# A change to a kernel

A Trainium2 kernel in raw Bass. Each change is traced through the code before it is run; then its result is given, and at the end why.

## The inputs

From the reference program:

~~~python
kernel_name = 'mk_xattn_ffn_d2_seqx_r8_3b5448'
~~~

The reference program's inputs, by name, type and shape:

~~~text
x: float32 [4, 256, 512]
ctx_4096: float32 [4, 1601, 512]
L0_xattn_Wq_d: float32 [512, 64]
L0_xattn_W_qk: float32 [64, 512]
L0_xattn_Wkv_d: float32 [512, 32]
L0_xattn_Wv_u: float32 [32, 512]
L0_ffn_weight_q: int32 [512, 512]
L0_ffn_scale: float32 [512, 4]
L0_ffn_zero_point: float32 [512, 4]
L0_ffn_bias: float32 [512]
L1_xattn_Wq: float32 [1536, 512]
L1_xattn_Wk: float32 [384, 512]
L1_xattn_Wv: float32 [384, 512]
L1_xattn_Wo: float32 [512, 1536]
L1_ffn_W: float32 [512, 512]
L1_ffn_b: float32 [512]
L1_ffn_A: float32 [512, 32]
L1_ffn_Bmat: float32 [32, 512]
L1_ffn_LiMEs: float32 [8, 32]
~~~

## The kernel

This version passes the check below. Parts that the changes do not touch are left out, as marked.

~~~python
from contextlib import ExitStack
import concourse.bass as bass
from concourse import mybir
F32 = mybir.dt.float32
F32R = mybir.dt.float32r
I32 = mybir.dt.int32
ALU = mybir.AluOpType
ACT = mybir.ActivationFunctionType
AX = mybir.AxisListType.X
ds = bass.ds
P = 128
BANK = 512
B, T, D = 4, 256, 512
NC = 1601
DC = D // P
TT = T // P
EPS = 1e-5
H0, HD0, LQ = 16, 32, 64
# ... lines 19 to 22 left out
NG = H0 // G
GC = G * T
QT = GC // P
R, NE = 32, 8
WK = KV1 * HD1
WV = WK + HD0
L1 = T
NK = T + NC
KT0, KT1 = -(-NC // P), -(-NK // P)
# ... lines 32 to 37 left out
class Chain:
    def __init__(self, engine, sem, per, b=0):
        self.engine, self.sem, self.n = engine, sem, 0
        self.base = b * per + ONE if per else 0
    def mark(self, ins):
        self.n += 1
        ins.then_inc(self.sem, 1)
    def link(self, ins):
        self.mark(ins)
        self.engine.wait_ge(self.sem, self.base + self.n)
def norm_stats(dve, chain, x, st, mv, between=lambda: None):
# ... lines 49 to 54 left out
def norm_root(engine, chain, mv, v, t, u, y, pause=lambda: None):
# ... lines 56 to 76 left out
def norm_apply(dve, chain, out, x, mv, y, between=lambda: None):
# ... lines 78 to 84 left out
def layernorm(dve, chain, out, x, st, mv, v, t, u, y, pause=lambda: None, between=lambda: None):
# ... lines 86 to 93 left out
def build(nc, A, out):
# ... lines 95 to 98 left out
    cv_scr = nc.dram_tensor("cv_scr", (B, P, KT0, HD0), F32, kind="Internal").ap()
# ... lines 100 to 103 left out
    with ExitStack() as ctx:
        def sb(name, shape, dt=F32):
            return ctx.enter_context(nc.sbuf_tensor(name, shape, dt))
        ident = sb("ident", [P, P])
        negid = sb("negid", [QT, QT])
        ps = ctx.enter_context(nc.psum_tensor("ps", [P, 8 * BANK], F32))
        ln = {n: sb(f"ln_{n}", s) for n, s in
              (("st", [P, TT, 6]), ("mv", [P, TT, 2]), ("v", [P, TT]), ("t", [P, TT]), ("u", [P, TT]), ("y", [P, TT]))}
        w1T = sb("w1T", [P, DC, D])
        home = [sb(f"home{i}", [P, n], F32R) for i, n in enumerate((NK + 1, 2 * GC, NK + 1))]
        key0 = sb("key0", [HD1 + QT, NK + 1], F32R)
        stored = {n: ctx.enter_context(nc.semaphore(n)) for n in
# ... lines 116 to 132 left out
def context_products(nc, A, ident, negid, ps, ln, home, key0, stored, wkvh, wkvl, wqh, wql, w0T, w1T, bias0, wqd, wvu, wqk, cq, cql, ast0,
                     k_scr, v_scr, cst_scr, cv_scr, wo_scr):
    SIZES = [3 * P, 3 * P, 3 * P, NC - 9 * P]
    TILES = [3, 3, 3, 4]
    NP = len(SIZES)
    N = B * NP
# ... lines 139 to 147 left out
    with ExitStack() as ctx:
        def sb(name, shape, dt=F32):
            return ctx.enter_context(nc.sbuf_tensor(name, shape, dt))
        def sem(name):
            return ctx.enter_context(nc.semaphore(name))
# ... lines 153 to 158 left out
        cn = sb("cn", [P, 2, 4, C0])
# ... lines 160 to 177 left out
        product = sem("group_product")
        w_small, xa_in, xa_done, step_a = sem("w_small_loaded"), sem("xa0_in"), sem("xa0_ready"), sem("dve_step0")
# ... lines 180 to 184 left out
        c_st = [stored[f"c_stored{i}"] for i in range(2)]
        o_st = [sem(f"wo_stored{i}") for i in range(2)]
        block = ctx.enter_context(nc.Block())
        def bank(i, n=BANK):
            return ps[:, i * BANK:i * BANK + n]
# ... lines 190 to 232 left out
        at, count = {}, {"act": 0, "dve": 0}
# ... lines 234 to 242 left out
        def read(g):
            return done[last_reader(g)], at[g][1]
        def rows_in(n, t):
            return min(P, SIZES[n % NP] - t * P)
# ... lines 247 to 255 left out
        def _(sp):
# ... lines 257 to 271 left out
            def load(n):
                b, p = divmod(n, NP)
# ... lines 274 to 276 left out
                sp.dma_start(cnat[:, n % 2, 0:3, :], A["ctx_4096"][b, r0:r0 + 3 * P].rearrange("(a p) d -> p a d", p=P))\
                    .then_inc(ctx_in[n % 2], 16)
                if TILES[p] == 4:
                    if n >= NP:
                        sp.wait_ge(tp, DC * (n - NP + 1))
                    sp.dma_start(ctail[0:rows_in(n, 3), :], A["ctx_4096"][b, r0 + 3 * P:NC])\
# ... lines 283 to 295 stand in the diff
                    sp.dma_start(w0i[:, :, :], A["L0_ffn_weight_q"].rearrange("(a p) i -> p a i", p=P)).then_inc(w_0, 16)
                    sp.dma_start(w0s[:, :, :], A["L0_ffn_scale"].rearrange("(a p) i -> p a i", p=P)).then_inc(w_0, 16)
                    sp.dma_start(w0z[:, :, :], A["L0_ffn_zero_point"].rearrange("(a p) i -> p a i", p=P)).then_inc(w_0, 16)
                elif n == 2:
                    sp.dma_start(wqd[:, :, :], A["L0_xattn_Wq_d"].rearrange("(c p) n -> p c n", p=P)).then_inc(w_small, 16)
                elif n == 6:
                    sp.wait_ge(cs_st, 16 * NP)
                    sp.dma_start(key0[0:HD1, 0:NC].bitcast(F32), cst_scr[0]).then_inc(key_in, 16)
                elif n == 7:
                    sp.wait_ge(w_deq, DC)
                    sp.dma_start(bias0[:, :], A["L0_ffn_bias"].rearrange("(a n) -> a n", a=1).to_broadcast([P, D]))\
                        .then_inc(w_small, 16)
                    sp.wait_ge(*turned(("w", TURNS.rindex("0"))))
                    for half in range(2):
                        for r in range(3):
                            sp.dma_start(wqk_in[half * LQ:(half + 1) * LQ, :, r * HD0:(r + 1) * HD0],
                                         A["L0_xattn_W_qk"].rearrange("l (h e) -> l h e", e=HD0)).then_inc(w_qk, 16)
                elif n == 4:
                    sp.wait_ge(const, 5)
                    for h in range(2):
                        for c in range(2):
                            sp.dma_start(wvu[64 * h:64 * h + HD0, c:2 * NG:2, h, 0:HD0], up[:, h, :, c, :])\
                                .then_inc(w_small, 16)
# ... lines 319 to 325 left out
            for n in range(N):
# ... lines 327 to 330 left out
                for j in range(KB):
                    r0 = L1 + p * 3 * P
                    sp.wait_ge(*read(("k", n, j)))
# ... lines 334 to 337 left out
                if n == 8:
                    sp.wait_ge(wqk_lo, 1)
                    sp.dma_start(xa[:, :, :], A["x"][0].rearrange("(t p) d -> p t d", p=P)).then_inc(xa_in, 16)
                for w in weights_of(n + 1):
                    load_w(w)
                for t in range(TILES[p]):
                    sp.wait_ge(*read(("v", n, t)))
                    for w in weights_of(n)[t:t + 1]:
                        kind, i = turn_of(w)
                        if kind == "o":
                            r, kv = divmod(i, KV1)
                            sp.wait_ge(*read(("w", w)))
# ... lines 350 to 364 left out
        def _(pool):
# ... lines 366 to 381 left out
        def _(pe):
            def open_bank(g):
                n = at[g][0]
                if n >= 4:
                    pe.wait_ge(*read(order[n - 4]))
                return bank_of(g)
            def turn(n):
# ... lines 389 to 391 left out
                pe.wait_ge(ctx_in[s], 16 * sum(1 + (TILES[m % NP] == 4) for m in range(s, n + 1, 2)))
# ... lines 393 to 427 left out
            def values_of(n, t):
# ... lines 429 to 438 left out
                mm.then_inc(product, 1)
            def turn_c(n):
                out = open_bank(("c", n))
                for t in range(TILES[n % NP]):
                    pe.wait_ge(*read(("v", n, t)))
# ... lines 444 to 446 left out
                mm.then_inc(product, 1)
            def turn_x(half):
# ... lines 449 to 454 left out
                mm.then_inc(product, 1)
            def latent_queries():
                out = open_bank(("cq",))
                pe.wait_ge(*read(("x", 1)))
                pe.wait_ge(w_small, 16 * 6)
# ... lines 460 to 463 left out
                mm.then_inc(product, 1)
            def latent_keys(hp):
                out = open_bank(("a", hp))
                if hp == 0:
                    pe.wait_ge(*read(("cq",)))
# ... lines 469 to 471 left out
                mm.then_inc(product, 1)
            def first_max(i):
                out = open_bank(("m", i))
                if i == 0:
                    pe.wait_ge(const, 12)
                    pe.wait_ge(key_in, 16)
                    pe.wait_ge(*read(("a", 1)))
                j, (k0, _, k) = i // KC, cuts[i % KC]
                pe.matmul(out[:, 0:k], ast0[0:HD1, j * P:(j + 1) * P], key0[0:HD1, k0:k0 + k], start=True, stop=True)\
                    .then_inc(product, 1)
            def first_row():
                out = open_bank(("row",))
                pe.wait_ge(mx_done, 1)
                pe.transpose(out[0:QT, 0:P], mx[:, :], ident[:, :]).then_inc(product, 1)
# ... lines 486 to 511 left out
        def _(act):
            act.dma_start(wd[:, :, :], A["L0_xattn_Wkv_d"].rearrange("(c p) n -> p c n", p=P)).then_inc(w_d, 16)
            def piece_hi(n):
                k = SIZES[n % NP]
                if n >= 2:
                    act.wait_ge(*turned(("v", n - 2, TILES[n % NP - 2] - 1)))
                for half in range(2):
                    act.wait_ge(tp, DC * n + 2 * half + 2)
                    src = ps[:, 2 * half * BANK:(2 * half + 2) * BANK].rearrange("p (c m) -> p c m", c=2)
                    act.copy(xh[n % 2][:, 2 * half:2 * half + 2, 0:k], src[:, :, 0:k]).then_inc(xh_done, 1)
            def weight(w):
# ... lines 523 to 527 left out
                if kind == "0":
                    act.copy(w0T[:, :, i * P:(i + 1) * P], src).then_inc(done["act"], 1)
                elif kind == "o":
                    if i >= 2:
                        act.wait_ge(o_st[i % 2], 32 * (i // 2))
                    act.copy(wo_out[:, i % 2, 0, :], bank_of(("w", w))[0:HD1, :]).then_inc(w_hi, 1)
                elif kind == "q":
                    act.copy(wqh[:, :, i * P:(i + 1) * P], src).then_inc(w_hi, 1)
                else:
                    c0 = i * P if kind == "k" else WK + HD0 + i * P
                    act.copy(wkvh[:, :, c0:c0 + P], src).then_inc(w_hi, 1)
            def keys_hi(n, j):
# ... lines 540 to 542 left out
                act.copy(kst[j][:, 0, 0:SIZES[n % NP]], bank_of(("k", n, j))[:, 0:SIZES[n % NP]]).then_inc(k_hi, 1)
            def values_hi(n, t):
                m = rows_in(n, t)
# ... lines 546 to 548 left out
                act.copy(vst[0:m, 0, t, :], bank_of(("v", n, t))[0:m, HD0:WV]).then_inc(v_hi, 1)
            def c_copy(n):
                act.wait_ge(*turned(("c", n)))
# ... lines 552 to 557 stand in the diff
                        weight(g[1])
                        if g[1] == 0:
                            piece_hi(0)
                            act.wait_ge(w_d, 16)
                            act.copy(wkvh[:, :, WK:WK + HD0], wd[:, :, :]).then_inc(wd_hi, 1)
                    elif g[0] == "k":
                        keys_hi(n, g[2])
                        if g[2] == 1 and n + 1 < N:
# ... lines 566 to 573 left out
                    elif g[0] == "cq":
                        act.wait_ge(*turned(g))
                        act.copy(cq[:, :], bank_of(g)[:, 0:T]).then_inc(cq_hi, 1)
                    elif g[0] == "a":
# ... lines 578 to 581 left out
                        act.copy(ast0[0:HD1, g[1] * BANK:(g[1] + 1) * BANK], bank_of(g)[0:HD1, :]).then_inc(a_hi, 1)
                    elif g[0] == "c":
                        c_copy(g[1])
                    if g == ("k", 8, 1):
                        act.wait_ge(w_qk, 16 * 6)
                        act.copy(wqk[:, :, :], wqk_in).then_inc(wqk_hi, 1)
        @block.vector
        def _(dve):
# ... lines 590 to 604 left out
            def weight(w):
# ... lines 606 to 609 left out
                if kind == "1":
                    dve.wait_ge(*turned(("w", w)))
                    dve.tensor_copy(w1T[:, :, i * P:(i + 1) * P], src).then_inc(done["dve"], 1)
                    return
                dve.wait_ge(w_hi, split_weights(w))
                if kind == "o":
                    dve.tensor_tensor(wo_out[:, i % 2, 1, :], bank_of(("w", w))[0:HD1, :], wo_out[:, i % 2, 0, :],
                                      ALU.subtract).then_inc(done["dve"], 1)
                else:
                    c0 = {"k": i * P, "v": WK + HD0 + i * P, "q": i * P}[kind]
                    hi, lo = (wqh, wql) if kind == "q" else (wkvh, wkvl)
                    dve.tensor_tensor(lo[:, :, c0:c0 + P], src, hi[:, :, c0:c0 + P], ALU.subtract).then_inc(done["dve"], 1)
# ... lines 622 to 626 left out
            def values_lo(n, t):
# ... lines 628 to 630 left out
                if t == 0 and n >= 2:
                    dve.wait_ge(c_st[n % 2], c_stored(n - 2))
# ... lines 633 to 640 left out
            def group(n, g):
                if g[0] == "w":
                    weight(g[1])
                    if g[1] == 0:
                        piece_lo(0)
                        dve.wait_ge(wd_hi, 1)
                        dve.tensor_tensor(wkvl[:, :, WK:WK + HD0], wd[:, :, :], wkvh[:, :, WK:WK + HD0],
                                          ALU.subtract).then_inc(wd_lo, 1)
# ... lines 649 to 656 left out
                elif g[0] == "cq":
                    dve.wait_ge(cq_hi, 1)
                    dve.tensor_tensor(cql[:, :], bank_of(g)[0:LQ, 0:T], cq[0:LQ, :], ALU.subtract).then_inc(done["dve"], 1)
                elif g[0] == "a":
                    lo = ast0[2 * HD0:3 * HD0, g[1] * BANK:(g[1] + 1) * BANK]
                    dve.wait_ge(a_hi, g[1] + 1)
                    dve.tensor_tensor(lo, bank_of(g)[2 * HD0:3 * HD0, :], lo, ALU.subtract).then_inc(done["dve"], 1)
# ... lines 664 to 688 left out
def latent_attention_and_ffn(nc, A, ident, negid, ps, ln, home, key0, stored, wkvh, wkvl, wqh, wql, w0T, bias0, wqd, wvu, wqk, cq, cql, ast0,
                             cst_scr, cv_scr, q_scr, k_scr, v_scr, x_scr):
    S = B * NG
    KT = KT0
# ... lines 693 to 702 left out
    OB, M0, RB, SB = 3, 4, 4, 3
    HW = HD0 + 1
    with ExitStack() as ctx:
        def sb(name, shape, dt=F32):
            return ctx.enter_context(nc.sbuf_tensor(name, shape, dt))
        def sem(name):
            return ctx.enter_context(nc.semaphore(name))
        x = sb("x", [P, 2, TT, D])
        xn = sb("xn", [P, TT, D])
# ... lines 712 to 734 left out
        product = sem("ring_product")
# ... lines 736 to 741 left out
        def bank(i, n=BANK):
            return ps[:, i * BANK:i * BANK + n]
# ... lines 744 to 752 left out
        def beside(s):
            b, g = divmod(s, NG)
            e, f = b - 1, b + 1
            extra, tail = {LEAD + 2: [("raise", s - 1)]} if s else {5 * i + 4: [("a", 0, 4 + i)] for i in range(4)}, []
            if g == 0 and e >= 0:
                extra |= {20: [("xt", e, 0, 0)], 21: [("xt", e, 0, 1)], 23: [("a", b, 4)], 25: [("a", b, 5)],
                          27: [("a", b, 6)], 29: [("a", b, 7)]}
                tail = [("ffn", e, 0), ("ffn", e, 1)]
            if g == 1 and e >= 0:
                extra |= {18: [("xt", e, 1, 0)], 19: [("xt", e, 1, 1)], 23: [("q", e, 0)], 28: [("q", e, 1)]}
                tail = [("q", e, 2)]
            if g == 2 and e >= 0:
                extra |= {12: [("q", e, 3)], 17: [("q", e, 4)]}
                tail = [("q", e, 5)] if e < B - 2 else []
            if g == 2 and f < B:
                extra |= {20: [("xat", f, 0)], 21: [("xat", f, 1)], 24: [("cq", f)], 27: [("a", f, 0)], 30: [("a", f, 1)]}
            if g == 3 and 0 <= e < B - 2:
                extra |= {21: [("q", e, 6)], 27: [("q", e, 7)]}
                tail = [("q", e, 8), ("q", e, 9)]
            if g == 3 and f < B:
                extra |= {12: [("a", f, 2)], 16: [("a", f, 3)]}
            main, ahead = [], maxima(s + 2, 0, LEAD)
            for i in range(LEAD if s else 0, NI):
                main += extra.get(i, []) + maxima(s + 1, i, i + 1)
            return main, [("row", s + 1)] + ahead[:LEAD // 2], tail + ahead[LEAD // 2:]
# ... lines 778 to 814 left out
        at, order, count = {}, [], {"act": 0, "dve": 0}
# ... lines 816 to 823 left out
        def read(g):
            return (row_read, g[1]) if g[0] == "row" else (done[last_reader(g)], at[g][1])
# ... lines 826 to 830 left out
        def _(sp):
# ... lines 832 to 889 left out
        def _(pool):
# ... lines 891 to 919 left out
        def _(pe):
# ... lines 921 to 974 left out
            def ring_item(g):
# ... lines 976 to 978 left out
                if g[0] == "max":
                    _, s, i = g
                    (b, grp), (j, ch) = divmod(s, NG), divmod(i, len(cuts))
                    k0, _, k = cuts[ch] if s < S else next_cuts[ch]
# ... lines 983 to 1048 left out
        def _(act):
# ... lines 1050 to 1063 left out
            def ring_item(g):
                if g[0] not in ("xat", "cq", "a", "xt", "q") or g[0] == "xt" and g[2:] == (0, 1):
                    return
                src = bank_of(g)
                act.wait_ge(*turned(g))
                if g[0] == "xat":
                    act.copy(xaT[:, 2 * g[2]:2 * g[2] + 2, :], src.rearrange("p (c m) -> p c m", c=2)).then_inc(done["act"], 1)
                elif g[0] == "cq":
                    act.copy(cq[:, :], src[:, 0:T]).then_inc(cq_hi, 1)
                elif g[0] == "a":
                    act.copy(ast[g[2] // 4][0:HD1, g[2] % 4 * BANK:(g[2] % 4 + 1) * BANK], src[0:HD1, :]).then_inc(ahi, 1)
                elif g[0] == "xt":
                    dst = (xth if g[2] else xT)[:, 2 * g[3]:2 * g[3] + 2, :]
                    act.copy(dst, src.rearrange("p (c m) -> p c m", c=2)).then_inc(xth_done if g[2] else done["act"], 1)
                else:
                    _, e, u = g
                    if qkv_free(e, u):
                        act.wait_ge(q_st[u % 2], qkv_free(e, u))
                    act.copy(qst[:, u % 2, 0, 0:width(u)].bitcast(F32R), src[:, 0:width(u)]).then_inc(qhi, 1)
# ... lines 1083 to 1094 left out
        def _(dve):
            wait_context_stored(dve)
            chain_a, chain = Chain(dve, step_a, 0), Chain(dve, step_f, 0)
# ... lines 1098 to 1107 left out
            def end_norm():
                _, n, x_rows, out, chain_of, ready = waiting.pop()
# ... lines 1110 to 1120 left out
            def attended(s, src):
# ... lines 1122 to 1133 left out
                dve.wait_ge(*read(("raise", s)))
                dve.wait_ge(step_f, chain.n)
# ... lines 1136 to 1139 left out
                dve.wait_ge(step_f, chain.n)
            def ring_item(g):
# ... lines 1142 to 1144 left out
                if g[0] == "max":
                    _, s, i = g
# ... lines 1147 to 1152 left out
                    if i == NI - 1:
                        dve.wait_ge(*read(g))
# ... lines 1155 to 1170 left out
                elif g[0] == "cq":
                    dve.wait_ge(cq_hi, g[1])
                    dve.tensor_tensor(cql[:, :], src[0:LQ, 0:T], cq[0:LQ, :], ALU.subtract).then_inc(done["dve"], 1)
                elif g[0] == "a":
                    lo = ast[g[2] // 4][2 * HD0:3 * HD0, g[2] % 4 * BANK:(g[2] % 4 + 1) * BANK]
                    dve.wait_ge(ahi, 8 * g[1] + g[2] - 3)
                    dve.tensor_tensor(lo, src[2 * HD0:3 * HD0, :], lo, ALU.subtract).then_inc(done["dve"], 1)
                elif g[0] == "xt":
# ... lines 1179 to 1182 left out
                    else:
                        dve.wait_ge(xth_done, 2 * g[1] + g[3] + 1)
                        dve.tensor_tensor(xtl[:, cols, :], src.rearrange("p (c m) -> p c m", c=2), xth[:, cols, :],
                                          ALU.subtract).then_inc(done["dve"], 1)
                elif g[0] == "ffn":
                    _, e, t = g
                    xs = x[:, e % 2, t, :]
                    dve.wait_ge(*turned(g))
                    dve.tensor_tensor(xs, src, xs, ALU.add).then_inc(done["dve"], 1)
                    dve.wait_ge(*read(g))
# ... lines 1193 to 1195 left out
                else:
                    _, e, u = g
# ... lines 1198 to 1201 left out
            for g in to_read:
                ring_item(g)
# ... lines 1204 to 1207 left out
def grouped_attention(nc, A, ident, negid, ps, ln, home, key0, stored, q_scr, k_scr, v_scr, x_scr, wo_scr, sum_scr, o_scr, w1T, out):
    S = B * KV1
    KT = KT1
    keys = [P] * (KT - 1) + [NK - (KT - 1) * P]
    cuts = widths(NK, 4)
    NI = QT * len(cuts)
# ... lines 1214 to 1219 stand in the diff
    OWN = ("invert", "normal", "low")
    with ExitStack() as ctx:
        def sb(name, shape, dt=F32):
            return ctx.enter_context(nc.sbuf_tensor(name, shape, dt))
        def sem(name):
            return ctx.enter_context(nc.semaphore(name))
# ... lines 1226 to 1240 left out
        pf = sb("pf", [P, 2, BANK])
        xTs = sb("xT1", [P, 2, DC, T])
        x = sb("x1", [P, B, TT, D])
        xn = sb("xn1", [P, TT, D])
        o = sb("o1", [P, GC])
        oh = sb("o1h", [HD1, GC], F32R)
        ol = sb("o1l", [HD1, GC], F32R)
# ... lines 1248 to 1262 stand in the diff
        sc = sb("sc", [2, 4])
        dg = sb("dg", [2, 2])
        scl = sb("scl", [P, 2])
        lg = sb("lg", [P, B, NE])
        pb = sb("pb", [P, B, NE])
        top = sb("top", [P, B, NE])
        wt = sb("wt", [P, B, NE])
        r4 = sb("r4", [P, B])
        wT = sb("wT", [NE, B * P])
        sums = sb("sums", [QT, P])
        w_small, const = sem("w_small1"), sem("const1")
# ... lines 1274 to 1279 left out
        on_done, osh_done, osl_done = sem("o_normal"), sem("o_stacked_hi"), sem("o_stacked_lo")
        ring_mm, ring_done, mxr_done = sem("ring_product"), sem("ring_read"), sem("max_ready1")
        row_mm, row_done = sem("max_turned1"), sem("max_row1")
# ... lines 1283 to 1290 stand in the diff
        OB, M0, RB, SB = 3, 5, 3, 3
        def bank(i, n=BANK):
            return ps[:, i * BANK:i * BANK + n]
# ... lines 1294 to 1296 left out
        def beside(s):
            maxima = [("max", s + 1, i) for i in range(NI)] if s + 1 < S else []
            if s == 0:
                return [None] * 12 + maxima
            if s == S:
                return [("h", *LATE[0]), ("sum", s - 1, 0)] + [("out", s - 1, i) for i in range(TT * G)]
            e = (s - 1) // KV1 - 1 if s % KV1 == 1 else -1
            later = [("turn", e, 0), ("turn", e, 1), ("h", e, 0), ("h", e, 1), ("z", e, 0), ("h8", e, 0), ("dl", e, 0)] \
                if e >= 0 else [None] * 7
            later = [None if item and item[0] == "h" and item[1:] in LATE else item for item in later]
            most = maxima or [None] * NI
            own = [(kind, s - 1, 0) for kind in ("invert", "normal", "low")]
            order = most[:11] + own[:1] + most[11:13] + later[:2] + most[13:17] + [None] + most[17:19] + own[1:2] + [None] + \
                later[2:3] + most[19:22] + [None] + most[22:24] + later[3:4] + most[24:26] + later[4:6] + most[26:28] + \
                later[6:] + [None, None] + own[2:]
            for i in range(NO):
                order += [("stacked", s - 1, i)] + most[28 + 2 * i:30 + 2 * i]
# ... lines 1314 to 1320 stand in the diff
        for s in range(S + 1):
            for item in beside(s) + (last_batch() if s == S else []):
                if item and item[0] not in OWN:
                    ring[item] = len(ring)
        def xT_of(e):
            return xTs[:, e % 2, :, :] if e < B - 1 else orec[:, :].rearrange("p (c m) -> p c m", c=DC)
        def read(kind, a, i):
            return ring_done, ring[kind, a, i] + 1
# ... lines 1329 to 1331 left out
        def _(sp):
# ... lines 1333 to 1360 left out
                sp.dma_start(x[:, b, :, :].rearrange("p a d -> p (a d)"), x_scr[b]).then_inc(x_in, 16)
            wait_latents_stored(sp)
            load_v(0, 0, FIRST, v0_in)
# ... lines 1364 to 1377 stand in the diff
            load_q(1, 1)
            load_values(1)
            load_k(2, 0)
# ... lines 1381 to 1384 left out
            for s in range(S):
                if 0 < s < S - 1:
# ... lines 1387 to 1398 left out
            for n in range(B * TT):
                b, t = divmod(n, TT)
# ... lines 1401 to 1404 left out
        def _(pool):
            wait_latents_stored(pool)
            ready = Chain(pool, const, 0)
            ready.link(pool.memset(vh[:, :, :, HD1:HD1 + 1].bitcast(F32), 1.0))
# ... lines 1409 to 1415 stand in the diff
                    cols = slice(half * BANK, (half + 1) * BANK)
# ... lines 1417 to 1422 stand in the diff
                n = ring[kind, a, i]
                at = bank(M0 + n % RB)
                if n >= RB:
                    pe.wait_ge(ring_done, n - RB + 1)
                if kind == "max":
# ... lines 1428 to 1433 left out
                    k0, _, k = cuts[ch]
# ... lines 1435 to 1460 left out
                elif kind == "turn":
                    if i == 0:
                        pe.wait_ge(n_done, a + 1)
                    for c in range(2):
                        for t in range(TT):
                            mm = pe.transpose(at[:, c * T + t * P:c * T + (t + 1) * P],
                                              xn[:, t, (2 * i + c) * P:(2 * i + c + 1) * P], ident[:, :])
                elif kind == "h":
                    if i == 0:
                        pe.wait_ge(*read("turn", a, 1))
                    for c in range(DC):
# ... lines 1472 to 1486 stand in the diff
                pe.transpose(bank(M0)[0:QT, 0:P], mx[:, :], ident[:, :]).then_inc(row_mm, 1)
            def scores(s, kt, fill):
                n = s * KT + kt
# ... lines 1490 to 1505 left out
            def values(s, kt, fill):
# ... lines 1507 to 1515 left out
                for half in range(2):
                    out, cols = bank(OB + half)[0:HD1 + 1, :], slice(half * BANK, (half + 1) * BANK)
# ... lines 1518 to 1520 left out
                    pe.wait_ge(plo, 2 * n + half + 1)
                    mm = pe.matmul(out, vh[0:m, s % 2, kt, :], pl[0:m, n % 2, cols], start=False, stop=(kt == KT - 1))
                    if half == 0:
                        fill()
# ... lines 1525 to 1531 stand in the diff
                    if item and item[0] not in OWN:
                        ring_item(*item)
                if s == 0:
                    scores(0, 0, lambda: None)
                for kt in range(KT):
# ... lines 1537 to 1539 left out
                    elif s + 1 < S:
                        scores(s + 1, 0, lambda: None)
                    if s + 1 < S and kt == KT - 2:
                        max_rows(s + 1)
                    late = kt > KT - 4
                    values(s, kt, (lambda: None) if late else fill)
# ... lines 1546 to 1581 stand in the diff
            wait_latents_stored(act)
            def probs(s, kt):
                n = s * KT + kt
                if n >= 2:
                    act.wait_ge(av_mm, n - 1)
                for half in range(2):
                    src = bank((2 * n + half) % SB)[0:keys[kt], :]
                    cols = slice(half * BANK, (half + 1) * BANK)
                    act.wait_ge(s_mm, 2 * n + half + 1)
                    act.activation(ph[0:keys[kt], n % 2, cols], src, ACT.Exp, scale=S1).then_inc(phi, 1)
                    if 2 * n + half >= 2:
                        act.wait_ge(plo, 2 * n + half - 1)
                    act.activation(pf[0:keys[kt], half, :], src, ACT.Exp, scale=S1).then_inc(exp_done, 1)
# ... lines 1595 to 1600 left out
            def spread_parts(s):
                act.wait_ge(rec_out, 16 * (s + 1))
                act.dma_start(orec[0:HD1, :], sum_scr.to_broadcast([HD1, GC])).then_inc(rec_in, 16)
# ... lines 1604 to 1611 left out
            def stacked_hi(s):
# ... lines 1613 to 1615 left out
                act.copy(osh[:, :, :], os[:, :, :]).then_inc(osh_done, 1)
            probs(0, 0)
            for s in range(S):
# ... lines 1619 to 1625 left out
                if s + 1 < S:
                    probs(s + 1, 0)
                act.wait_ge(av_mm, (s + 1) * KT)
                if s:
                    act.wait_ge(o_out, 16 * s)
                for half in range(2):
# ... lines 1632 to 1641 stand in the diff
                dve.wait_ge(*read("max", s, NI - 1))
                if s > 1:
                    dve.wait_ge(row_mm, s - 1)
                dve.reduce_max(mx[:, :], pm[:, :, :], AX).then_inc(mxr_done, 1)
            def rows_of(s):
                dve.wait_ge(row_mm, s)
                shift_rows(dve, qh[s % 3][HD1:HD1 + QT, :], bank(M0)[0:QT, 0:P], negid).then_inc(row_done, 1)
            def ring_item(kind, a, i):
                n = ring[kind, a, i]
                at = bank(M0 + n % RB)
                if kind == "max" and i == 0 and a > 1:
                    dve.wait_ge(mxr_done, a - 1)
                if kind == "out":
                    dve.wait_ge(*(read("out", a, i - TT) if i >= TT else read("sum", a, 0)))
                if kind == "stacked":
                    if a % KV1:
                        dve.wait_ge(*read("stacked", a - 1, i))
                    elif i == 0:
                        dve.wait_ge(x_in, 16 * (a // KV1 + 1))
                dve.wait_ge(ring_mm, n + 1)
                if kind == "max":
                    j, ch = i // len(cuts), i % len(cuts)
                    ins = dve.reduce_max(pm[:, j, ch:ch + 1], at[:, 0:cuts[ch][1]], AX)
                elif kind == "sum":
                    ins = dve.reciprocal(rec[:, :], at[:, 0:QT])
                elif kind == "out":
                    xs = x[:, a // KV1, i % TT, :]
                    ins = dve.scalar_tensor_tensor(xs, at, rec[:, i:i + 1], xs, ALU.mult, ALU.add)
                elif kind == "stacked":
                    xs = x[:, a // KV1, i // (D // OW), i % (D // OW) * OW:(i % (D // OW) + 1) * OW]
                    ins = dve.tensor_tensor(xs, at[:, 0:OW], xs, ALU.add)
                elif kind == "turn":
                    ins = dve.tensor_copy(xT_of(a)[:, 2 * i:2 * i + 2, :], at.rearrange("p (c m) -> p c m", c=2))
# ... lines 1675 to 1681 stand in the diff
                    ins = dve.tensor_copy(dlall[:, a, :], at[:, 0:NE])
                ins.then_inc(ring_done, 1)
            chain = Chain(dve, step, 0)
            def normalise(e, pause):
                dve.wait_ge(*(read("stacked", KV1 * e + KV1 - 1, NO - 1) if e < B - 1 else read("out", S - 1, TT * G - 1)))
                layernorm(dve, chain, xn, x[:, e, :, :], ln["st"], ln["mv"], ln["v"], ln["t"], ln["u"],
                          ln["y"], pause, pause).then_inc(n_done, 1)
# ... lines 1689 to 1691 left out
            def normal_o(s):
                dve.wait_ge(rec_in, 16 * (s + 1))
                dve.tensor_tensor(o[0:HD1, :], o[0:HD1, :], orec[0:HD1, :], ALU.mult).then_inc(on_done, 1)
            def stacked_lo(s):
                dve.wait_ge(osh_done, s + 1)
                dve.tensor_tensor(osl[:, :, :], os[:, :, :], osh[:, :, :].bitcast(F32), ALU.subtract).then_inc(osl_done, 1)
            wait_latents_stored(dve)
# ... lines 1699 to 1707 stand in the diff
                    for _ in range(n):
                        item = next(items, None)
                        if item and item[0] in OWN:
                            {"invert": invert, "normal": normal_o, "low": stacked_lo}[item[0]](s - 1)
                        elif item:
                            ring_item(*item)
                if s % KV1 == 1 and s > 1:
                    normalise((s - 1) // KV1 - 1, lambda: fill(1))
                for kt in range(KT):
                    late = kt > KT - 4
                    if kt + 1 < KT:
                        fill(2)
                    if not late:
                        fill(2)
                    if s + 1 < S and kt == KT - 3:
                        max_all(s + 1)
                        rows_of(s + 1)
            dve.wait_ge(oh_done, 1)
            dve.tensor_tensor(ol[:, :], o[0:HD1, :], oh[:, :].bitcast(F32), ALU.subtract).then_inc(ol_done, 1)
# ... lines 1727 to 1732 stand in the diff
            flat = "p b e -> p (b e)"
            dve.wait_ge(ring_done, len(ring))
            for i, rows in enumerate((h8all, dlall)):
                sf = rows[:, :, :].rearrange(flat)
                link(dve.scalar_tensor_tensor(ab[:, i, :], sf, -1.0, sf, ALU.mult, ALU.max))
            dve.reduce_max(pmx[:, :], ab[:, :, :], AX).then_inc(to_pe, 1)
            dve.wait_ge(from_pe, 1)
            link(dve.reduce_max(sc[:, 0:1], bank(2)[0:2, 0:P], AX))
            link(dve.tensor_scalar(sc[:, 1:2], sc[:, 0:1], 1e-6, None, ALU.max))
# ... lines 1742 to 1748 stand in the diff
                return a.rearrange("p (b o) -> p b o", o=1).broadcast_to([P, B, NE])
            link(dve.reduce_max(r4[:, :], lg[:, :, :], AX))
            dve.tensor_tensor(lg[:, :, :], lg[:, :, :], over(r4[:, :]), ALU.subtract).then_inc(to_exp, 1)
# ... lines 1752 to 1754 left out
            link(dve.tensor_tensor(pb[:, :, :], pb[:, :, :], over(r4[:, :]), ALU.mult))
            for b in range(B):
                link(dve.max(top[:, b, :], pb[:, b, :]))
            dve.tensor_tensor(lg[:, :, :], pb[:, :, :], top[:, :, 1:2].broadcast_to([P, B, NE]), ALU.subtract)\
                .then_inc(to_exp, 1)
            dve.wait_ge(from_exp, 2)
            link(dve.tensor_scalar(wt[:, :, :], wt[:, :, :], 1.0, None, ALU.add))
            link(dve.reciprocal(wt[:, :, :], wt[:, :, :]))
            link(dve.tensor_tensor(wt[:, :, :], wt[:, :, :], pb[:, :, :], ALU.mult))
            link(dve.reduce_sum(r4[:, :], wt[:, :, :], AX))
# ... lines 1765 to 1778 stand in the diff
                dve.tensor_tensor(x[:, b, t, :], delta_bank(n), x[:, b, t, :], ALU.add).then_inc(y_done, 1)
_INS = ["x", "ctx_4096", "L0_xattn_Wq_d", "L0_xattn_W_qk", "L0_xattn_Wkv_d", "L0_xattn_Wv_u", "L0_ffn_weight_q",
        "L0_ffn_scale", "L0_ffn_zero_point", "L0_ffn_bias", "L1_xattn_Wq", "L1_xattn_Wk", "L1_xattn_Wv",
        "L1_xattn_Wo", "L1_ffn_W", "L1_ffn_b", "L1_ffn_A", "L1_ffn_Bmat", "L1_ffn_LiMEs"]
# ... lines 1783 to 1797 left out
~~~

## The check

Each version is built for the chip and then run in the instruction-level simulator with its race detector on. The run must end, and the outputs must be finite and agree with the reference within bounds. A version can fail by a data race, a semaphore race, a deadlock, NaN or inf, wrong values, a read of memory that it has not written, or a refusal by the build. The simulator fills memory that was never written with NaN and refuses most reads of bytes that still belong to an earlier tile.

## Change 1, to the kernel above

~~~diff
--- before.py
+++ after.py
@@ -283,13 +283,15 @@
                         .then_inc(ctx_in[n % 2], 16)
             def store_c(n):
                 b, p = divmod(n, NP)
+                if TILES[p] == 4:
+                    m = rows_in(n, 3)
+                    sp.wait_ge(*read(("v", n, 3)))
+                    sp.dma_start(cv_scr[b, 0:m, KT0 - 1, :], cn[0:m, n % 2, 3, 0:HD0]).then_inc(c_st[n % 2], 16)
                 sp.wait_ge(*read(("c", n)))
                 sp.dma_start(cst_scr[b, :, p * 3 * P:p * 3 * P + SIZES[p]], cs[:, 0:SIZES[p]].bitcast(F32))\
                     .then_inc(cs_st, 16)
-                sp.dma_start(cv_scr[b, :, 3 * p:3 * p + 3, :], cn[:, n % 2, 0:3, 0:HD0]).then_inc(c_st[n % 2], 16)
-                if TILES[p] == 4:
-                    m = rows_in(n, 3)
-                    sp.dma_start(cv_scr[b, 0:m, KT0 - 1, :], cn[0:m, n % 2, 3, 0:HD0]).then_inc(c_st[n % 2], 16)
+                if n < N - 1:
+                    sp.dma_start(cv_scr[b, :, 3 * p:3 * p + 3, :], cn[:, n % 2, 0:3, 0:HD0]).then_inc(c_st[n % 2], 16)
             up = A["L0_xattn_Wv_u"].rearrange("l (g h c e) -> l h g c e", g=NG, h=2, c=2)
             def load_small(n):
                 if n == 1:
@@ -552,6 +554,9 @@
                 if n:
                     act.wait_ge(cs_st, 16 * n)
                 act.copy(cs[:, 0:SIZES[n % NP]], bank_of(("c", n))[0:C0, 0:SIZES[n % NP]]).then_inc(c_hi, 1)
+                if n == N - 1:
+                    b, p = divmod(n, NP)
+                    act.dma_start(cv_scr[b, :, 3 * p:3 * p + 3, :], cn[:, n % 2, 0:3, 0:HD0]).then_inc(c_st[n % 2], 16)
             for n in range(N + 1):
                 for g in groups(n):
                     if g[0] == "w":
@@ -1214,6 +1219,8 @@
     FIRST = 4
     OC = G * HD1 // P
     OW = D
+    KZ = 3
+    ZB = KZ * R
     NU = H1 * HD1 // T + -(-WK // T) + TT
     NO = TT * D // OW
     LATE = [(B - 2, 0), (B - 2, 1), (1, 1)]
@@ -1248,15 +1255,17 @@
         rec = sb("rec1", [P, G * TT])
         pm = sb("pm1", [P, QT, len(cuts)])
         mx = sb("mx1", [P, QT])
-        aw = sb("aw", [P, DC, R])
+        aw = sb("aw", [P, DC, KZ * R])
         liT = sb("liT", [R, NE])
         bias8 = sb("bias8", [P, NE])
-        z = sb("z", [R, B, T])
+        z = sb("z", [ZB, B, T])
         h8all = sb("h8all", [P, B, NE])
         dlall = sb("dlall", [P, B, NE])
-        zp = sb("zp", [R + 1, B, T])
-        li = sb("li", [NE, R])
-        bm = sb("bm", [R + 1, D])
+        zp = sb("zp", [ZB + 2, B, T], F32R)
+        li = sb("li", [NE, KZ, R])
+        bm = sb("bm", [ZB + 2, D])
+        bmr = sb("bm_parts", [ZB + 2, D], F32R)
+        sign = sb("part_sign", [ZB + 2, 1])
         ones2 = sb("ones2", [2, P])
         ab = sb("ab", [P, 2, B * NE])
         pmx = sb("pmx", [P, 2])
@@ -1283,8 +1292,10 @@
         s_mm, phi, exp_done, plo = sem("scores1"), sem("probs_hi"), sem("probs1"), sem("probs_lo")
         av_mm, o_done, n_done = sem("values1"), sem("o_copied1"), sem("x_normal")
         oh_done, ol_done = sem("o_hi"), sem("o_lo")
+        late_mm, last_mm, last_xT = sem("late_products"), sem("last_turned"), [sem("last_xT0"), sem("last_xT1")]
         step, w_mix, mix_ones = sem("dve_step1"), sem("w_mixture"), sem("mixture_ones")
         to_exp, from_exp, to_pe, from_pe = sem("exp_asked"), sem("exp_given"), sem("pe_asked"), sem("pe_given")
+        scale_out, zp_hi, zp_step = sem("scale_copied"), sem("zp_hi"), sem("zp_step")
         bm_done, zp_done, d_mm, y_done, o_st = sem("bm_scaled"), sem("zp_ready"), sem("delta_product"), sem("y_ready"), \
             sem("out_stored")
         block = ctx.enter_context(nc.Block())
@@ -1314,7 +1325,7 @@
             return order
         def last_batch():
             e = B - 1
-            return [("h", *late) for late in LATE[1:]] + [("turn", e, 0), ("turn", e, 1), ("z", e, 0), ("h8", e, 0), ("dl", e, 0)]
+            return [("z", e, 0), ("h8", e, 0), ("dl", e, 0)]
         def delta_bank(n):
             return bank(4 + n % 4 if n < (B - 1) * TT else n % TT)
         ring = {}
@@ -1364,14 +1375,16 @@
             load_values(0)
             load_k(1, 0)
             load_q(1, 0)
-            sp.dma_start(aw[:, :, :], A["L1_ffn_A"].rearrange("(c p) r -> p c r", p=P)).then_inc(w_small, 16)
+            for k in range(KZ):
+                sp.dma_start(aw[:, :, k * R:(k + 1) * R], A["L1_ffn_A"].rearrange("(c p) r -> p c r", p=P)).then_inc(w_small, 16)
             with nc.allow_non_contiguous_dma(reason="256 values"):
                 sp.dma_start(liT[:, :], A["L1_ffn_LiMEs"].rearrange("e r -> r e")).then_inc(w_small, 16)
             sp.dma_start(bias8[:, :], A["L1_ffn_b"][0:NE].rearrange("(a n) -> a n", a=1).to_broadcast([P, NE]))\
                 .then_inc(w_small, 16)
-            sp.dma_start(bm[0:R, :], A["L1_ffn_Bmat"]).then_inc(w_mix, 16)
-            sp.dma_start(bm[R:R + 1, :], A["L1_ffn_b"].rearrange("(a n) -> a n", a=1)).then_inc(w_mix, 16)
-            sp.dma_start(li[:, :], A["L1_ffn_LiMEs"]).then_inc(w_mix, 16)
+            for k in range(KZ):
+                sp.dma_start(bm[k * R:(k + 1) * R, :], A["L1_ffn_Bmat"]).then_inc(w_mix, 16)
+                sp.dma_start(li[:, k, :], A["L1_ffn_LiMEs"]).then_inc(w_mix, 16)
+            sp.dma_start(bm[ZB:ZB + 2, :], A["L1_ffn_b"].rearrange("(a n) -> a n", a=1).to_broadcast([2, D])).then_inc(w_mix, 16)
             load_wo(0)
             load_x(0)
             load_k(1, 1)
@@ -1409,7 +1422,7 @@
             ready.link(pool.memset(vl[:, :, :, HD1:HD1 + 1].bitcast(F32), 0.0))
             ones_ready = Chain(pool, mix_ones, 0)
             ones_ready.link(pool.memset(ones2[:, :], 1.0))
-            ones_ready.link(pool.memset(zp[R:R + 1, :, :], 1.0))
+            ones_ready.link(pool.memset(zp[ZB:ZB + 2, :, :].bitcast(F32), 1.0))
             for n in range(S * KT):
                 m = keys[n % KT]
                 for half in range(2):
@@ -1417,6 +1430,16 @@
                     pool.wait_ge(exp_done, 2 * n + half + 1)
                     pool.tensor_tensor(pl[0:m, n % 2, cols], pf[0:m, half, :], ph[0:m, n % 2, cols].bitcast(F32),
                                        ALU.subtract).then_inc(plo, 1)
+            exact = Chain(pool, zp_step, 0)
+            pool.wait_ge(plo, 2 * S * KT)
+            pool.wait_ge(scale_out, 1)
+            for b in range(B):
+                product = pf[R:2 * R, 1, b % 2 * T:(b % 2 + 1) * T]
+                scale = pf[R:2 * R, 0, b * P:(b + 1) * P].rearrange("r (a o) -> r a o", o=1).broadcast_to([R, P, 2])
+                exact.link(pool.tensor_tensor(product.rearrange("r (a n) -> r a n", n=2),
+                                              z[R:2 * R, b, :].rearrange("r (a n) -> r a n", n=2), scale, ALU.mult))
+                pool.wait_ge(zp_hi, b + 1)
+                pool.tensor_tensor(zp[R:2 * R, b, :], product, zp[R:2 * R, b, :].bitcast(F32), ALU.subtract).then_inc(zp_done, 1)
         @block.tensor
         def _(pe):
             def ring_item(kind, a, i):
@@ -1472,15 +1495,16 @@
                         mm = pe.matmul(at, xT_of(a)[:, c, i * P:(i + 1) * P], w1T[:, c, :], start=(c == 0), stop=(c == DC - 1))
                 elif kind == "z":
                     if a == B - 1:
-                        pe.wait_ge(*read("turn", a, 1))
+                        for half in range(2):
+                            pe.wait_ge(last_xT[half], 1)
                     for c in range(DC):
-                        mm = pe.matmul(at[0:R, 0:T], aw[:, c, :], xT_of(a)[:, c, :], start=(c == 0), stop=(c == DC - 1))
+                        mm = pe.matmul(at[0:ZB, 0:T], aw[:, c, :], xT_of(a)[:, c, :], start=(c == 0), stop=(c == DC - 1))
                 elif kind == "h8":
                     for c in range(DC):
                         mm = pe.matmul(at[:, 0:NE], xT_of(a)[:, c, 1:T:2], w1T[:, c, 0:NE], start=(c == 0), stop=(c == DC - 1))
                 else:
                     pe.wait_ge(*read("z", a, 0))
-                    mm = pe.matmul(at[:, 0:NE], z[:, a, 1:T:2], liT[:, :], start=True, stop=True)
+                    mm = pe.matmul(at[:, 0:NE], z[0:R, a, 1:T:2], liT[:, :], start=True, stop=True)
                 mm.then_inc(ring_mm, 1)
             def max_rows(s):
                 pe.wait_ge(mxr_done, s)
@@ -1525,7 +1549,7 @@
                 mm.then_inc(av_mm, 1)
             for s in range(S):
                 if s == 1:
-                    pe.wait_ge(w_small, 48)
+                    pe.wait_ge(w_small, 16 * (KZ + 2))
                 items = iter(beside(s))
                 def fill():
                     item = next(items, None)
@@ -1546,36 +1570,53 @@
                     if not late:
                         fill()
                 assert next(items, None) is None
-            for item in beside(S) + last_batch():
+            for item in beside(S):
                 ring_item(*item)
             pe.wait_ge(exp_done, 2 * S * KT)
             pe.wait_ge(o_done, 2 * S)
+            for n, (late_e, late_t) in enumerate(LATE[1:]):
+                for c in range(DC):
+                    mm = pe.matmul(bank(OB + n), xT_of(late_e)[:, c, late_t * P:(late_t + 1) * P], w1T[:, c, :],
+                                   start=(c == 0), stop=(c == DC - 1))
+                mm.then_inc(late_mm, 1)
+            pe.wait_ge(n_done, B)
+            for half in range(2):
+                for c in range(2):
+                    for t in range(TT):
+                        mm = pe.transpose(bank(half)[:, c * T + t * P:c * T + (t + 1) * P],
+                                          xn[:, t, (2 * half + c) * P:(2 * half + c + 1) * P], ident[:, :])
+                mm.then_inc(last_mm, 1)
+            for item in last_batch():
+                ring_item(*item)
+            own_steps = iter([(t, c) for t in range(TT) for c in range(DC)])
+            def own(steps):
+                for _ in range(steps):
+                    t, c = next(own_steps)
+                    pe.matmul(bank(t), xT_of(B - 1)[:, c, t * P:(t + 1) * P], w1T[:, c, :], start=(c == 0), stop=False)
+            own(1)
             pe.wait_ge(mix_ones, 2)
             pe.wait_ge(to_pe, 1)
             pe.matmul(bank(2)[0:2, 0:P], pmx[:, :], ident[:, :], start=True, stop=True).then_inc(from_pe, 1)
+            own(1)
             pe.wait_ge(to_pe, 2)
-            pe.matmul(bank(3)[:, 0:2], ones2[:, :], dg[:, :], start=True, stop=True).then_inc(from_pe, 1)
-            def own(t, c0, c1):
-                for c in range(c0, c1):
-                    pe.matmul(bank(t), xT_of(B - 1)[:, c, t * P:(t + 1) * P], w1T[:, c, :], start=(c == 0), stop=False)
-            own(0, 0, DC)
+            pe.matmul(bank(5)[:, 0:2], ones2[:, :], dg[:, :], start=True, stop=True).then_inc(from_pe, 1)
+            own(5)
             pe.wait_ge(to_pe, 3)
             for b in range(B):
                 mm = pe.matmul(bank(2)[0:NE, b * P:(b + 1) * P], wt[:, b, :], ident[:, :], start=True, stop=True)
             mm.then_inc(from_pe, 1)
-            own(1, 0, DC // 2)
+            own(1)
             pe.wait_ge(to_pe, 4)
-            pe.wait_ge(w_mix, 48)
-            pe.matmul(bank(3)[0:R, :], li[:, :], wT[:, :], start=True, stop=True).then_inc(from_pe, 1)
-            own(1, DC // 2, DC)
-            pe.wait_ge(bm_done, 1)
+            pe.wait_ge(w_mix, 16 * (2 * KZ + 1))
+            pe.matmul(bank(2)[0:ZB, :], li[:, :, :].rearrange("e k r -> e (k r)"), wT[:, :], start=True, stop=True).then_inc(from_pe, 1)
+            pe.wait_ge(bm_done, 2)
             for n in range(B * TT):
                 b, t = divmod(n, TT)
                 if t == 0:
                     pe.wait_ge(zp_done, b + 1)
                 if 4 <= n < (B - 1) * TT:
                     pe.wait_ge(y_done, n - 3)
-                pe.matmul(delta_bank(n), zp[:, b, t * P:(t + 1) * P], bm[:, :], start=(b < B - 1), stop=True)\
+                pe.matmul(delta_bank(n), zp[:, b, t * P:(t + 1) * P], bmr[:, :], start=(b < B - 1), stop=True)\
                     .then_inc(d_mm, 1)
         @block.scalar
         def _(act):
@@ -1632,10 +1673,15 @@
                     act.copy(o[0:HD1 + 1, half * BANK:(half + 1) * BANK], bank(OB + half)[0:HD1 + 1, :]).then_inc(o_done, 1)
                 send_sums(s)
             act.copy(oh[:, :], o[0:HD1, :]).then_inc(oh_done, 1)
+            act.wait_ge(last_mm, 1)
+            act.copy(xT_of(B - 1)[:, 0:2, :], bank(0).rearrange("p (c m) -> p c m", c=2)).then_inc(last_xT[0], 1)
             act.wait_ge(to_exp, 1)
             act.activation(pb[:, :, :], lg[:, :, :], ACT.Exp).then_inc(from_exp, 1)
             act.wait_ge(to_exp, 2)
             act.activation(wt[:, :, :], lg[:, :, :], ACT.Exp, scale=-2.0).then_inc(from_exp, 1)
+            act.wait_ge(plo, 2 * S * KT)
+            act.wait_ge(from_pe, 4)
+            act.copy(pf[R:2 * R, 0, :], bank(2)[R:2 * R, :]).then_inc(scale_out, 1)
         @block.vector
         def _(dve):
             def max_all(s):
@@ -1675,7 +1721,7 @@
                 elif kind == "h":
                     ins = dve.tensor_tensor(x[:, a, i, :], at, x[:, a, i, :], ALU.add)
                 elif kind == "z":
-                    ins = dve.tensor_copy(z[:, a, :], at[0:R, 0:T])
+                    ins = dve.tensor_copy(z[:, a, :], at[0:ZB, 0:T])
                 elif kind == "h8":
                     ins = dve.tensor_tensor(h8all[:, a, :], at[:, 0:NE], bias8[:, :], ALU.add)
                 else:
@@ -1699,9 +1745,16 @@
             for i in (1, 2):
                 dve.memset(kh[i][HD1:HD1 + QT, :].bitcast(F32), 1.0).then_inc(ones, 1)
                 dve.memset(kh[i][0:HD1, NK:NK + 1].bitcast(F32), 0.0).then_inc(ones, 1)
-            dve.wait_ge(w_small, 48)
-            dve.wait_ge(w_mix, 48)
-            dve.tensor_scalar(bm[0:R, :], bm[0:R, :], 16.0 / R, None, ALU.mult).then_inc(bm_done, 1)
+            dve.wait_ge(w_small, 16 * (KZ + 2))
+            dve.wait_ge(w_mix, 16 * (2 * KZ + 1))
+            lows, bias = slice(2 * R, ZB), slice(ZB, ZB + 2)
+            chain.link(dve.tensor_scalar(bm[0:ZB, :], bm[0:ZB, :], 16.0 / R, None, ALU.mult))
+            chain.link(dve.tensor_copy(bmr[:, :], bm[:, :]))
+            dve.tensor_tensor(bmr[lows, :], bm[lows, :], bmr[lows, :].bitcast(F32), ALU.subtract).then_inc(bm_done, 1)
+            chain.link(dve.tensor_scalar(sign[bias, :], ident[bias, ZB + 1:ZB + 2], -2.0, 1.0, ALU.mult, ALU.add))
+            chain.link(dve.tensor_scalar(bm[bias, :], bm[bias, :], ident[bias, ZB + 1:ZB + 2], None, ALU.mult))
+            dve.scalar_tensor_tensor(bmr[bias, :], bmr[bias, :].bitcast(F32), sign[bias, :], bm[bias, :], ALU.mult, ALU.add)\
+                .then_inc(bm_done, 1)
             for s in range(S):
                 items = iter(beside(s))
                 def fill(n):
@@ -1727,6 +1780,8 @@
             for item in beside(S):
                 ring_item(*item)
             normalise(B - 1, lambda: None)
+            dve.wait_ge(last_mm, 2)
+            dve.tensor_copy(xT_of(B - 1)[:, 2:4, :], bank(1).rearrange("p (c m) -> p c m", c=2)).then_inc(last_xT[1], 1)
             for item in last_batch():
                 ring_item(*item)
             link = chain.link
@@ -1742,7 +1797,7 @@
             link(dve.reciprocal(sc[:, 2:3], sc[:, 1:2]))
             dve.tensor_scalar(dg[:, :], ident[0:2, 0:2], sc[:, 2:3], 0.5, ALU.mult, ALU.mult).then_inc(to_pe, 1)
             dve.wait_ge(from_pe, 2)
-            link(dve.tensor_copy(scl[:, :], bank(3)[:, 0:2]))
+            link(dve.tensor_copy(scl[:, :], bank(5)[:, 0:2]))
             link(dve.tensor_scalar(pb[:, :, :], dlall[:, :, :], scl[:, 1:2], None, ALU.mult))
             link(dve.scalar_tensor_tensor(lg[:, :, :], h8all[:, :, :], scl[:, 0:1], pb[:, :, :], ALU.mult, ALU.add))
             def over(a):
@@ -1765,14 +1820,20 @@
             link(dve.tensor_scalar(r4[:, :], r4[:, :], 1e-9, None, ALU.add))
             link(dve.reciprocal(r4[:, :], r4[:, :]))
             dve.tensor_tensor(wt[:, :, :], wt[:, :, :], over(r4[:, :]), ALU.mult).then_inc(to_pe, 1)
+            def add_late(n):
+                e, t = LATE[1 + n]
+                dve.wait_ge(late_mm, n + 1)
+                link(dve.tensor_tensor(x[:, e, t, :], bank(OB + n), x[:, e, t, :], ALU.add))
+            add_late(0)
             dve.wait_ge(from_pe, 3)
             dve.tensor_copy(wT[:, :], bank(2)[0:NE, :]).then_inc(to_pe, 1)
+            add_late(1)
             dve.wait_ge(from_pe, 4)
             for b in range(B):
-                dve.tensor_tensor(zp[0:R, b, :].rearrange("r (a n) -> r a n", n=2),
+                dve.tensor_tensor(zp[0:ZB, b, :].rearrange("r (a n) -> r a n", n=2),
                                   z[:, b, :].rearrange("r (a n) -> r a n", n=2),
-                                  bank(3)[0:R, b * P:(b + 1) * P].rearrange("r (a o) -> r a o", o=1).broadcast_to([R, P, 2]),
-                                  ALU.mult).then_inc(zp_done, 1)
+                                  bank(2)[0:ZB, b * P:(b + 1) * P].rearrange("r (a o) -> r a o", o=1).broadcast_to([ZB, P, 2]),
+                                  ALU.mult).then_inc(zp_hi, 1)
             for n in range(B * TT):
                 b, t = divmod(n, TT)
                 dve.wait_ge(d_mm, n + 1)
~~~

### Trace

1. The hunks, in order.
- `store_c`: the `cv_scr` tail store (rows of tile 3) moves ahead of the `read(("c", n))` wait. The main store is skipped for n = N-1 = 15.
- `c_copy` on the scalar queue issues that skipped store, on `c_st[1]`.
- Constants: KZ = 3, ZB = 96.
- Tiles: `aw`, `z`, `zp` (98 rows, F32R), `li`, `bm`, and new `bmr` and `sign`.
- New semaphores: late, last, scale and zp.
- `last_batch` loses its "h" and "turn" items.
- Loads: `w_small` gets 5 DMAs and `w_mix` gets 7.
- Pool: memset of rows 96:98, then a new `exact` loop using `pf` as scratch.
- PE: late products in banks 3 and 4, transposes in banks 0 and 1, `own` split up, the scale product in bank 2, `scl` in bank 5.
- Act: a copy of bank 0 and a copy of bank 2 rows 32:64.
- Vector: `bmr` parts, `add_late`, a 96-row `zp`.

2. `store_c`. Does the early tail read `cn` before it is written? `sp.wait_ge(*read(("v", n, 3)))` is the same wait that `turn_c` uses before PE reads `cn`, so it is covered. For n = 15, act follows `turned(("c", 15))`, and PE had waited for every `("v", 15, t)`. The writes therefore reach act through `product`.

3. Counts on `c_st[1]` for n = 15: 16 from SP and 16 from act, the same 32 as before. The wait `c_st[n % 2] >= c_stored(n - 2)` in `values_lo` at t = 0 comes before either n = 15 store is issued. No early increment can satisfy it. This closes.

4. Load counts. `aw` has 3, `liT` 1 and `bias8` 1, giving 80 = 16 * (KZ + 2). For `w_mix`, three `bm` blocks, three `li` blocks and one bias give 112 = 16 * 7. Both waits ask for full totals.

5. `bmr`. Rows 0:64 hold the rounded weight, and rows 64:96 hold the weight minus its rounding. For rows 96 and 97, `ident[bias, 97:98]` is 0 and 1, so `sign` is 1 and -1 and the fp32 bias becomes 0 and b. The result is hi on row 96 and b - hi on row 97. Starts 64 and 96 are quadrant starts. Each dependent step follows a `chain.link`. The unlinked `bmr[lows]` touches rows 64:96 only, disjoint from rows 96:98. `bm_done` reaches 2.

6. Algebra of the product. `zp` rows 0:32 and 64:96 hold the rounded product, and rows 32:64 hold its remainder. Against hi, hi and low weights this gives hi*hi + lo*hi + hi*lo, plus the bias. The values are sound. The ones rows are covered by `mix_ones` at 2.

7. Late products. `LATE[1:]` is (2,1) and (1,1), in banks 3 and 4, after `o_done` reached 2S. `xT_of(2)` and `xT_of(1)` are the two halves of `xTs`, and `xT_of(3)` is `orec`, so neither is overwritten. Could delta n = 0 in bank 4 overwrite the late product before `add_late(1)` reads it? PE waits `zp_done` 1, which needs `zp_hi` 1, which vector issues after the linked `add_late(1)`. That is ordered.

8. Last turn. PE waits `exp_done` and `n_done`, then transposes into banks 0 and 1. Act reads bank 0 after `last_mm` 1, and vector reads bank 1 after 2. "z" for a = 3 waits both `last_xT`, so `own` cannot write banks 0 and 1 while they are being read. The `own` steps number 1+1+5+1 = 8, which matches TT * DC = 8, and each bank starts at c = 0.

9. Deadlock of the tail. Act: `oh`, `last_mm` 1, `to_exp` 1 and 2, `from_pe` 4. PE reaches `last_mm` after `n_done` B, which vector gives after `beside(S)`. `to_pe` runs through 4 and `from_pe` through 4 alternately. Pool waits `scale_out`, then `zp_hi`. No cycle appears. Ring numbering uses the shortened `last_batch` in all three places.

10. Pool scratch. `pf` plane 0 is rewritten by act after `plo` reached 2*S*KT, so pool's reads are over. Plane 1 has the same guard. For b = 2 the product reuses the half that the subtract of b = 0 read. The same cores own partitions 32:64, and the linked product of b = 1 lies between. Each `zp` subtract follows `zp_hi` b + 1 and the linked product. All operands are in SBUF.

11. Bank 5 for `scl`: PE writes it after `to_pe` 2, when every ring read is done. Delta n = 1 in bank 5 comes far later, after `zp_done` 1.

12. Bank 2 after the fourth product. PE writes `bank(2)[0:ZB, :]` with `.then_inc(from_pe, 1)`. Earlier vector reads of bank 2 ended before `to_pe` 4. Two engines then read it. Act: `act.wait_ge(from_pe, 4)` followed by `act.copy(pf[R:2 * R, 0, :], bank(2)[R:2 * R, :])`. Vector: `dve.wait_ge(from_pe, 4)` followed by four `tensor_tensor` with `bank(2)[0:ZB, b * P:(b + 1) * P]`.

13. Does anything order those reads? Vector waits for no `scale_out`; only pool does. Act waits for no `zp_hi`. Vector's intervening `add_late(1)` runs alongside PE's fp32 product, so both engines are typically released by the same increment. Act streams 512 columns, and vector streams four times 256 elements over partitions 0:96. Both cover bank 2, partitions 32:64.

14. Is a read against a read harmless? The Trainium skill's PSUM page says that ScalarE and VectorE on one bank and 32-partition quadrant at once raise `PSUM_COLLISION`, reads against reads included, and that the readers mostly get wrong data. In the printed code, the other act/vector pairs on one bank (`cq_hi`, `a_hi`, `ahi`, `xth_done`, `w_hi`) make vector wait for act's copy. Here that wait is missing.

15. Weighing. Values, counts, slots and waits elsewhere close. SBUF grows by roughly 3 KiB per partition and its total cannot be formed from the printed lines. The one open place is the pair of unordered readers of bank 2, met on nearly every schedule. It counts as a failure if the detector treats two readers of a bank as a conflict, as the chip does. The forecast is a PSUM bank conflict between `act.copy(pf[R:2 * R, 0, :], ...)` and vector's `zp` products, with real doubt over whether read against read is flagged.

Verdict before the run: it fails with a data race (chance of passing: 46 in 100).

### Result

The version failed with a data race.

~~~text
PsumBankConflict: PSUM bank conflict (core 0): Activation READ(ps) and the earlier DVE READ(ps) both use PSUM bank 2, partitions 32-63, and nothing orders them: the earlier instruction is DVE instruction #1853 and engine Activation is only synchronized with DVE instructions through #1848.
Prior Instruction I-22364 : DVE TensorTensor out=[dt.float32r@zp_set+768:[[1024, 96], [1, 256]]] in=[dt.float32@z_set+768:[[1024, 96], [1, 256]], dt.float32@ps_set+1408:[[4096, 96], [1, 128], [0, 2]]] op=AluOpType.mult  update:S[zp_hi]++1
Current Instruction I-20847 : ACT TensorCopy wait:S[pe_given]>=4 out=[dt.float32@pf_set+32768:[[1024, 32], [1, 512]]] in=[dt.float32@ps_set+132096:[[4096, 32], [1, 512]]]  update:S[scale_copied]++1
~~~

## Trying a fix

Step 13 found this: the DVE row is the b = 3 product (ps_set+1408, zp_set+768), the Activation row is the scale copy, and both are released by pe_given at 4. Vector must wait for scale_copied before its four products.

~~~diff
--- before.py
+++ after.py
@@ -1830,4 +1830,5 @@
             add_late(1)
             dve.wait_ge(from_pe, 4)
+            dve.wait_ge(scale_out, 1)
             for b in range(B):
                 dve.tensor_tensor(zp[0:ZB, b, :].rearrange("r (a n) -> r a n", n=2),
~~~

The increment of `scale_out` comes with completion of the only late scalar read of bank 2, so all four vector reads follow it. That copy waits for `plo` and `from_pe`, neither of which needs `zp_hi`, so no cycle forms. The count stays 1 and nothing is allocated. The later deltas use banks 4 to 7, 0 and 1. The remaining risk is a fault in the pool remainder loop or in values, which the first stop hid. Chance of passing: 88 in 100.

The patched version passed the check.

The run confirms that the wait on `scale_out` removes the reported conflict and that no later fault stops the run; the patched version was not run on a chip. It cures the fault: the scalar copy now completes before the first product. What it gives up is any overlap of that copy with vector's four products, which the shared quadrant forbids. The rest of the change stays, and the printed code shows no other place to mend.

## Why change 1 failed

The rule is in the message and on the Trainium skill's PSUM page alike: two engines on one bank and quadrant need an order, reads against reads included.

In the kernel before the change, only vector read the scale product, then in bank 3, and act had no copy of it, so PE's increment was order enough for that single reader.

A chip run (not run) would be exposed too: the skill page measured `PSUM_COLLISION`, status 1004, and mostly wrong data for overlapping ScalarE and VectorE reads.

The trace in hindsight. The forecast was right. Steps 12 and 13 decided it, by asking what orders the two readers of bank 2 and finding only the shared `from_pe` wait. Step 14 supplied the rule. The result settles the doubt of step 15 over whether read against read is flagged: it is. Step 13's "typically released by the same increment" is a guess about timing that no run shows, and the message needs only the missing order. Step 3 leans on the left-out `c_stored`. The patched version passed with that one order added, which bears the cause out.

To carry over. When a change gives a second engine a read of a PSUM result, check whether the two reads share a bank and a 32-partition quadrant. If they do, a wait, direct or through other engines, must order one after the other's completion. A shared wait on the producer's semaphore gives no such order, and the pair is a conflict even though neither writes.
